# A change to a kernel

A Trainium2 kernel in raw Bass. Each change is traced through the code before it is run; then its result is given, and at the end why.

## The inputs

The reference program's inputs, by name, type and shape:

~~~text
L0_attn_x: float32 [8, 1024, 256]
L0_attn_Wq: float32 [256, 256]
L0_attn_Wk: float32 [256, 256]
L0_attn_Wv: float32 [256, 256]
L0_attn_Wo: float32 [256, 256]
L0_ffn_q_node_w: float32 [15, 256]
L0_ffn_q_node_b: float32 [15]
L0_ffn_q_w1: float32 [16, 256, 64]
L0_ffn_q_b1: float32 [16, 64]
L0_ffn_q_w2: float32 [16, 64, 256]
L0_ffn_q_b2: float32 [16, 256]
L0_ffn_k_node_w: float32 [15, 256]
L0_ffn_k_node_b: float32 [15]
L0_ffn_k_w1: float32 [16, 256, 64]
L0_ffn_k_b1: float32 [16, 64]
L0_ffn_k_w2: float32 [16, 64, 256]
L0_ffn_k_b2: float32 [16, 256]
L0_ffn_v_node_w: float32 [15, 256]
L0_ffn_v_node_b: float32 [15]
L0_ffn_v_w1: float32 [16, 256, 64]
L0_ffn_v_b1: float32 [16, 64]
L0_ffn_v_w2: float32 [16, 64, 256]
L0_ffn_v_b2: float32 [16, 256]
~~~

## The kernel

This version passes the check below. Parts that the changes do not touch are left out, as marked.

~~~python
from contextlib import ExitStack
import concourse.bass as bass
from concourse import mybir
from concourse.alu_op_type import AluOpType as ALU
ACT = mybir.ActivationFunctionType
F32 = mybir.dt.float32
F32R = mybir.dt.float32r
BF16 = mybir.dt.bfloat16
P = 128
LN_EPS = 1e-5
B, S, C = 8, 1024, 256
HEADS, DH = 16, 16
WIN = 64
# ... lines 14 to 16 left out
GH = 8
DV = DH + 1
XPAD = HALO + S + (P - HALO)
VT = XPAD // P
KPAD = HALO + S + HALO
STEPS = GH * QT
SPLIT_ROWS = 6 * DH
ROWS = SPLIT_ROWS + 3
NETS = 3
LEAVES, LEAF_W = 16, 64
NODES = LEAVES - 1
NODE_PAD = 16
NCOL = NETS * LEAVES
TILE = 256
N_TILES = (B * S + LEAVES * (TILE - 1)) // TILE
TAB = 48
OUT_ROWS = N_TILES * TILE
CLEAR = 8 * P
CLEARS = 12
# ... lines 36 to 42 stand in the diff
    0: ["V0", "V1", "V2", "R3", "V3", "V4", "S0", "q0", "q1", "k0", "k1", "d0", "T0", "T1", "K0", "X0", "X1"],
    1: ["O0", "O1", "O2", "O3", "X2", "X3", "R0", "q0", "q1", "k0", "k1", "d0", "T0", "T1", "R1", "R2"],
}
START = {
    0: [0, 4, 8, 12, 16, 20, 24, 28, 32, 36, 40, 44, 45, 49, 53, 57, 61],
    1: [0, 4, 8, 12, 16, 20, 24, 28, 32, 36, 40, 44, 45, 49, 53, 61],
}
MAX_AT = (18, 34, 50, 66)
PROJ = "qkd"
WIN_LAGS = (29, 31)
EXP_LAGS, EXP2_LAG = (30, 32), 33
BASE_LAG = 34
PV_LAGS = (34, 35, 36, 37)
TOTAL_LAG, PAIR_LAG = 38, 39
VALUES_AT = (24, 45)
SUM_COPY_AT = 61
OUTSIDE = -30000.0
# ... lines 60 to 66 stand in the diff
    u = 2 * b + g
    return {
        "T": 1 <= u <= 2 * B,
        "q": 0 <= u + 1 < 2 * B, "k": 0 <= u + 1 < 2 * B, "d": 0 <= u + 1 < 2 * B,
        "X": b + 1 < B,
        "V": 0 <= b < B, "S": 0 <= b < B,
        "O": 1 <= b <= B,
        "R": 1 <= b <= B if g == 1 else 2 <= b <= B + 1,
        "K": 2 <= b <= B + 1,
    }[name[0]]
def before(kinds, b, g, j):
    n = 0
    for bb in range(-1, B + 2):
        for gg in (0, 1):
            for jj, name in enumerate(JOBS[gg]):
                if (bb, gg, jj) >= (b, g, j):
                    return n
                if name[0] in kinds and present(name, bb, gg):
                    n += 1
    return n
ALL_JOBS = "TqkXVSORK"
SPLIT_JOBS = "TqkXR"
def wait(eng, sem, value):
    if isinstance(value, int) and value <= 0:
        return
    eng.wait_ge(sem, value)
def alone(eng):
    eng.nop(nofuse=True)
def reuse(s, banks):
    return banks if s >= banks else next(n for n in range(1, STEPS + 1) if (s - n) % STEPS % banks == s % banks)
def wait_alone(eng, sem, value):
    if not isinstance(value, int) or value > 0:
        eng.wait_ge(sem, value)
        alone(eng)
class Shared:
    def __init__(self, nc, ctx):
        def sb(name, shape, dt=F32):
            return ctx.enter_context(nc.sbuf_tensor(name, shape, dt))
        self.xs = [nc.dram_tensor(f"sorted_x{n}", (IN_ROWS, C), F32).ap() for n in range(NETS)]
        self.ident = sb("ident", [P, P])
        self.neg_half = sb("neg_half", [P, QT])
        self.slot = sb("slot", [P, B, QT * NETS], mybir.dt.int32)
# ... lines 109 to 111 left out
    def scatter(self, pool, b, n, t, done):
        where = self.slot[:, b, NETS * t + n:NETS * t + n + 1]
        pool.indirect_dma_start(self.xs[n][:, :], bass.IndirectOffsetOnAxis(ap=where, axis=0),
                                self.y[:, b % 2, t, :], None, bounds_check=IN_ROWS - 1).then_inc(done, 16)
def window_attention(nc, x, w_q, w_k, w_v, w_o, nets, x1, keep):
    with ExitStack() as ctx:
        def sb(name, shape, dt=F32):
            return ctx.enter_context(nc.sbuf_tensor(name, shape, dt))
        def psum(name, shape):
            return ctx.enter_context(nc.psum_tensor(name, shape, F32))
        def sem(name):
            return ctx.enter_context(nc.semaphore(name))
        ident, neg_half, y = keep.ident, keep.neg_half, keep.y
        slot, tile_leaf, xs = keep.slot, keep.tile_leaf, keep.xs
# ... lines 126 to 144 left out
        row_max = [sb(f"row_max{g}", [P, STEPS]) for g in (0, 1)]
# ... lines 146 to 164 left out
        level1 = sb("level1", [P, QT * NETS, 2], BF16)
        level2 = sb("level2", [P, QT * NETS, 4], BF16)
        level3 = sb("level3", [P, QT * NETS, 8], BF16)
        row = rest[:, 0:QT * NCOL].rearrange("p (t l) -> p t l", l=LEAVES)
        sel = sb("sel", [P, (QT + 1) * NETS, LEAVES], BF16)
        slot_f = sb("slot_f", [P, QT * NETS])
        slot_more = sb("slot_more", [P, QT * NETS])
        state = sb("state", [P, 7, NCOL])
        count, cap, room, base, into, owner = (state[:, i] for i in range(6))
        used = state[:, 6, 0:NETS]
        got = sb("got", [P, NCOL])
        over = sb("over", [P, NCOL])
        pages = sb("pages", [P, NETS, LEAVES])
        upto = [sb(f"upto{i}", [P, NETS, LEAVES]) for i in (0, 1)]
        first = sb("first", [P, NETS, LEAVES])
        fresh = sb("fresh", [P, NCOL])
# ... lines 181 to 186 stand in the diff
        zeros = sb("zeros", [P, 2 * C])
        beyond = go[:].rearrange("p t k -> p (t k)")
        earlier = sb("earlier", [P, P], BF16)
        all_ones = sb("all_ones", [P, P], BF16)
        stats = sb("stats", [P, QT, 6])
        mean_var = sb("mean_var", [P, QT, 2])
        var_eps = sb("var_eps", [P, QT])
        rstd = sb("rstd", [P, QT])
        p_diff = [psum(f"p_diff{i}", [P, 512]) for i in range(2)]
        p_half = [psum(f"p_half{i}", [P, 512]) for i in range(3)]
        p_win = psum("p_win", [P, 512])
        p_pv = psum("p_pv", [P, 512])
        p_max = p_win[0:2 * QT, 384:512]
        p_node = p_win[:, 0:2 * NETS * NODE_PAD]
        p_raw = p_half[0][:, 0:2 * NETS * NODE_PAD]
# ... lines 202 to 210 left out
        s_jdone = sem("job_results_out_of_the_bank")
# ... lines 212 to 230 left out
        s_win = sem("window_scores")
        s_e1 = sem("first_exp")
        s_ww = sem("window_weights")
        s_pv = sem("pv_done")
        s_tot = sem("totals")
        s_inv = sem("inverse")
        s_att = sem("attention_pair")
        s_vsum1 = sem("v_sum_copied")
        s_vwin = [sem(f"v_win_loaded{g}") for g in (0, 1)]
        s_stats = sem("stats_ready")
        s_mv = sem("mean_var_ready")
        s_veps = sem("var_eps_ready")
        s_rstd = sem("rstd_ready")
        s_nz = sem("routing_constants")
        s_leaf_id = sem("leaf_numbers")
# ... lines 246 to 251 stand in the diff
        s_nt = sem("nodes_transposed")
        s_nhi = sem("nodes_hi")
        s_nlo = sem("nodes_lo")
        s_rn = sem("node_scores")
        s_go = sem("decisions")
        s_tree = sem("tree_step")
        s_pick = sem("pick_step")
        s_slot = sem("slots")
        s_scat = [sem(f"x1_scattered{i}") for i in (0, 1)]
        s_norm = sem("x1_ready")
        s_store = sem("x1_stored")
        block = ctx.enter_context(nc.Block())
        def x_tiles(t, b):
            return t[bass.ds(b, 1), :, :].rearrange("o (t p) c -> p (o t) c", p=P)
        def batches(unit):
# ... lines 267 to 271 left out
        def jobs(b, g, step, lag):
            if step - lag in START[g]:
                j = START[g].index(step - lag)
                name = JOBS[g][j]
                if present(name, b, g):
                    yield j, name[0], int(name[1:])
        def maxima(b, g, step, lag):
            for age in (1, 0):
                w = 2 * b + g - age
                for i in range(4):
                    if 0 <= w < 2 * B and MAX_AT[i] + lag == step + STEPS * age:
                        yield w, i, 4 * w + i
        def heads_before(t):
            return min(max((t - WIN_LAGS[1] + QT - 1) // QT, 0), 2 * B * GH)
        def maxima_before(t):
            return min(max((t - MAX_AT[0] + 2 * QT - 1) // (2 * QT), 0), 8 * B)
        def nodes(b, g, step, lag):
            for age in (1, 0):
                w = 2 * b + g - age
                for i in range(4):
                    if w % 2 and 1 <= w // 2 <= B and NODES_AT[i] + lag == step + STEPS * age:
                        yield w // 2 - 1, i, 4 * (w // 2 - 1) + i
        def nodes_start(r, i):
            return STEPS * (2 * r + 3) + NODES_AT[i]
        def nodes_before(t):
# ... lines 297 to 307 stand in the diff
                if k >= 0 and k % SCATTER_EVERY == 0 and k // SCATTER_EVERY < NETS * QT:
                    yield r, k // SCATTER_EVERY // QT, k // SCATTER_EVERY % QT
        def late(b, g, step, lag):
            for age in (1, 0):
                w = 2 * b + g - age
                for h in range(GH):
                    if 0 <= w < 2 * B and QT * h + lag == step + STEPS * age:
                        yield w, w % 2, h
        @block.sync
        def _(sp):
            for i, w in enumerate((w_q, w_k, w_v, w_o)):
                sp.dma_start(w_raw[:, i], w.rearrange("(a p) n -> p a n", p=P)).then_inc(s_w, 16)
            def unit(b, g):
                u = 2 * b + g
                if g == 0 and b == -1:
# ... lines 323 to 338 left out
            def load_x(b):
                wait_alone(sp, s_jmm, before(ALL_JOBS, b, 0, 0))
# ... lines 341 to 346 left out
            def clear(n, k):
                wait_alone(sp, s_nz, 6)
                rows = xs[n][CLEAR * k:CLEAR * k + CLEAR, :].rearrange("(p i j) c -> p i (j c)", p=P, j=2)
                sp.dma_start(rows, zeros[:].unsqueeze(1).to_broadcast([P, CLEAR // P // 2, 2 * C])).then_inc(s_clear, 16)
# ... lines 351 to 355 left out
            def load_stack(b, g, h):
# ... lines 357 to 361 left out
                wait_alone(sp, s_diff, STEPS * u + QT * (h + 1))
                rows = slice(DH * h, DH * h + DH)
                half = SPLIT_ROWS // 2
                for parts, stack, cols in ((q_parts, q_stack, slice(0, S)),
# ... lines 366 to 369 left out
                    else:
                        sources = parts[rows, 0:1, :].to_broadcast([DH, 3, parts.shape[2]]), parts[rows, 1:4, :]
# ... lines 372 to 379 left out
        def _(pool):
# ... lines 381 to 388 left out
            const(nc.gpsimd.affine_select(out=ident[:], in_=ident[:], compare_op=ALU.not_equal, fill=1.0,
                                          base=0, pattern=[[-1, P]], channel_multiplier=1))
            const(nc.gpsimd.affine_select(out=outside[:], in_=outside[:], compare_op=ALU.is_ge, fill=OUTSIDE,
                                          base=0, pattern=[[-1, WIN]], channel_multiplier=1))
            pool.wait_ge(s_const, 4)
            const(nc.gpsimd.affine_select(out=outside[:], in_=outside[:], compare_op=ALU.is_ge, fill=OUTSIDE,
                                          base=WIN - 1, pattern=[[1, WIN]], channel_multiplier=-1))
# ... lines 396 to 424 left out
            nc.gpsimd.affine_select(out=earlier[:], in_=earlier[:], compare_op=ALU.is_ge, fill=0.0,
                                    base=-1, pattern=[[1, P]], channel_multiplier=-1).then_inc(s_nz, 1)
            nc.gpsimd.memset(zeros[:], 0.0).then_inc(s_nz, 1)
            def table(i):
                if i < LEAVES:
                    nc.gpsimd.memset(leaf_id[:, :, i:i + 1], float(i)).then_inc(s_leaf_id, 1)
            def unit(b, g):
                u = 2 * b + g
                for s in range(STEPS):
                    if b == 0:
                        table(STEPS * g + s)
# ... lines 436 to 443 left out
                    for j, kind, i in jobs(b, g, s, 3):
                        if kind in PROJ:
                            k = before(PROJ, b, g, j)
# ... lines 447 to 449 left out
                            if kind == "d":
                                pool.wait_ge(s_drest, before("d", b, g, j) + 1)
                            else:
                                pool.wait_ge(s_jdone, before(ALL_JOBS, b, g, j) + 1)
                            alone(pool)
                            nc.gpsimd.tensor_copy(parts[:, 2, cols], rest[:]).then_inc(s_mid, 1)
                            pool.wait_ge(s_mid, k + 1)
                            nc.gpsimd.tensor_tensor(parts[:, low, cols], rest[:], parts[:, 2, cols],
                                                    ALU.subtract).then_inc(s_parts, 1)
                            copy, of = (0, 1) if kind == "q" else (3, 2)
                            nc.gpsimd.tensor_copy(parts[:, copy, cols], parts[:, of, cols]).then_inc(s_twice, 1)
                    for w, o, h in late(b, g, s, PAIR_LAG):
                        if h % 2:
                            pair(b, g, w, h // 2)
                    for r, n, t in scatters(b, g, s):
# ... lines 465 to 475 stand in the diff
                alone(pool)
                nc.gpsimd.tensor_copy(m_parts[:, 1, :], m_rest[:]).then_inc(s_mmid, 1)
                pool.wait_ge(s_mmid, k + 1)
                nc.gpsimd.tensor_tensor(m_parts[:, 2, :], m_rest[:], m_parts[:, 1, :],
                                        ALU.subtract).then_inc(s_mparts, 1)
                pool.wait_ge(s_mparts, k + 1)
                wait(pool, s_win, GH * (w - 1) + 2 * i + 2)
                alone(pool)
                for part in range(3):
                    row = SPLIT_ROWS + part
                    pool.dma_start(q_stack[row:row + 1, 2 * i:2 * i + 2, :],
                                   m_parts[:, part, :]).then_inc(s_mrow, 16)
            def values(b, g):
                pool.wait_ge(s_jdone, before(ALL_JOBS, b, 0, JOBS[0].index("V4")) + 1)
                wait(pool, s_pv, GH * (2 * b + g - 1))
                alone(pool)
# ... lines 492 to 495 left out
            def pair(b, g, w, p):
                k = 4 * w + p
                pool.wait_ge(s_inv, k + 1)
                if p == 0:
                    wait(pool, s_jdone, before(ALL_JOBS, w // 2, w % 2, JOBS[w % 2].index("T1") + 1))
                t = total[:, p % 2].rearrange("p (a q) d -> p a q d", a=2)
                r = inv[:, p % 2].rearrange("p (a q) -> p a q", a=2).unsqueeze(3).to_broadcast([P, 2, QT, DH])
                dst = att[:, :, 32 * p:32 * p + 32].rearrange("p q (a d) -> p a q d", a=2)
                for a in (0, 1):
                    ins = nc.gpsimd.tensor_tensor(dst[:, a], t[:, a, :, 0:DH], r[:, a], ALU.mult)
                ins.then_inc(s_att, 1)
            def spread(b):
                pool.wait_ge(s_mv, QT * (b + 1))
                alone(pool)
                nc.gpsimd.tensor_scalar(var_eps[:], mean_var[:, :, 1], LN_EPS, None, ALU.add).then_inc(s_veps, 1)
# ... lines 511 to 516 left out
        def _(pe):
            pe.wait_ge(s_const, 3)
            def three(out, l_hi, l_lo, r_hi, r_lo, first, last):
                for n, (l, r) in enumerate(((l_hi, r_hi), (l_lo, r_hi), (l_hi, r_lo))):
                    ins = nc.tensor.matmul(out, l, r, start=first and n == 0, stop=last and n == 2)
                return ins
            def job(b, g, j, kind, i, part):
                u = 2 * b + g
                if part == 0:
                    wait(pe, s_jdone, before(ALL_JOBS, b, g, j))
                    if JOBS[g][j - 1] == "k1":
                        wait(pe, s_kdiff, before("k", b, g, j) // 2)
# ... lines 529 to 543 left out
                if kind == "K":
                    blocks = sel[:].rearrange("p (t n) l -> p t (n l)", n=NETS)
                    ranks = p_job[:, 0:(QT + 1) * NCOL].rearrange("p (t k) -> p t k", k=NCOL)
                    if part == 0:
                        nc.tensor.matmul(ranks, earlier[:], blocks, start=True, stop=False, skip_group_check=True)
                    for t in range(4 * part, 4 * part + 4):
                        ins = nc.tensor.matmul(ranks[:, t + 1:QT + 1], all_ones[:],
                                               blocks[:, t:t + 1].to_broadcast([P, QT - t, NCOL]),
# ... lines 552 to 557 left out
                if kind in "qk":
                    w, c = PROJ.index(kind), part
# ... lines 560 to 569 left out
                if kind == "S":
                    for t in range(VT // 3 * part, VT // 3 * part + VT // 3):
                        ins = nc.tensor.matmul(p_job[:, 0:C].rearrange("p (h d) -> p h d", d=DH),
                                               ones[:].to_broadcast([P, P]),
# ... lines 574 to 582 left out
            def unit(b, g):
# ... lines 584 to 597 left out
                for s in range(STEPS):
                    if cur:
                        if s == 0:
                            scores(u, g, 0, s_diff)
                        if s + 1 < STEPS:
# ... lines 603 to 605 left out
                        if s + 1 < STEPS:
# ... lines 607 to 623 left out
            def node_scores(r, i, k):
                pe.wait_ge(s_jdone, before(ALL_JOBS, *route_job(r, i)) + 1)
# ... lines 626 to 633 left out
            def max_transpose(w, i, k):
                pe.wait_ge(s_max, STEPS * w + 2 * QT * (i + 1))
                wait(pe, s_e1, 2 * heads_before(2 * QT * k + MAX_AT[0]))
                alone(pe)
                nc.tensor.transpose(p_max, row_max[w % 2][:, 2 * QT * i:2 * QT * i + 2 * QT],
                                    ident[:]).then_inc(s_mt, 1)
            def scores(u, g, s, which):
                h, q = s // QT, s % QT
                k = STEPS * u + s
# ... lines 643 to 654 left out
            def window_scores(w, o, h, half):
# ... lines 656 to 662 left out
                nc.tensor.matmul(p_win[:].rearrange("p (i j) -> p i j", j=WIN), ident_b[:],
                                 outside[:].unsqueeze(1).to_broadcast([P, NBLK // 2, WIN]),
                                 start=True, stop=False, skip_group_check=True)
                edge = slice((512 - WIN) * half, (512 - WIN) * half + WIN)
                nc.tensor.matmul(p_win[:, edge], ident_b[:], pads[:, half:half + 1].to_broadcast([P, WIN]),
# ... lines 668 to 677 left out
            def minus_blocks(w, o, h):
# ... lines 679 to 681 left out
                nc.tensor.matmul(p_pv[:, 0:2 * QT * DV].rearrange("p (i d) -> p i d", d=DV),
                                 neg_one[:].to_broadcast([P, P]), v_win[o][:, :, h, :], start=True, stop=False,
# ... lines 684 to 703 left out
        def _(act):
# ... lines 705 to 707 left out
            def job(b, g, j, kind, i):
                u = 2 * b + g
                if kind == "d":
                    act.wait_ge(s_kdiff, before("d", b, g, j) + 1)
                    nc.scalar.activation(d_parts[:, 0, :], k_diff, ACT.Copy).then_inc(s_dhi, 1)
                    return
                act.wait_ge(s_jmm, before(ALL_JOBS, b, g, j) + 1)
# ... lines 715 to 732 left out
                if kind == "V":
# ... lines 734 to 737 left out
                    nc.scalar.activation(
                        v_tiles[:, 2 * i:2 * i + n, :, 0:DH],
                        p_job[:, 0:C * n].rearrange("p (t h d) -> p t h d", d=DH, h=HEADS),
                        ACT.Copy).then_inc(s_jdone, 1)
            def unit(b, g):
# ... lines 743 to 747 left out
                for s in range(STEPS):
                    if cur:
                        k = STEPS * u + s
# ... lines 751 to 776 left out
        def _(dve):
# ... lines 778 to 781 left out
            nc.vector.memset(v_sum[0][:, :, DH:DV], float(S))
            nc.vector.memset(sel[:, QT * NETS:, :], 0.0).then_inc(s_tree, 1)
            nc.vector.memset(state[:], 0.0).then_inc(s_state, 1)
            for w in range(4):
                dve.wait_ge(s_whi, w + 1)
                nc.vector.tensor_tensor(w_lo[:, w], w_raw[:, w], w_hi[:, w].bitcast(F32),
                                        ALU.subtract).then_inc(s_wlo, 1)
            def job(b, g, j, kind, i):
                u = 2 * b + g
                if kind == "d":
                    dve.wait_ge(s_dhi, before("d", b, g, j) + 1)
                    dve.wait_ge(s_parts, before(PROJ, b, g, j))
                    nc.vector.tensor_tensor(rest[:], k_diff, d_parts[:, 0, :], ALU.subtract).then_inc(s_drest, 1)
                elif kind in SPLIT_JOBS:
                    dve.wait_ge(s_jact, before(SPLIT_JOBS, b, g, j) + 1)
                else:
                    dve.wait_ge(s_jmm, before(ALL_JOBS, b, g, j) + 1)
                if kind == "T":
                    nc.vector.tensor_tensor(at_lo[:, 1 - g, 512 * i:512 * i + 512], p_job[:],
                                            at_hi[:, 1 - g, 512 * i:512 * i + 512].bitcast(F32),
                                            ALU.subtract).then_inc(s_jdone, 1)
                if kind == "R":
                    nc.vector.tensor_tensor(rt_lo[:], p_job[:].rearrange("p (c n) -> p c n", c=2),
                                            rt_hi[:].bitcast(F32), ALU.subtract).then_inc(s_jdone, 1)
                if kind == "K":
# ... lines 807 to 812 stand in the diff
                                            room.unsqueeze(1).to_broadcast([P, QT, NCOL]), ALU.is_ge).then_inc(s_pick, 1)
                    nc.vector.tensor_tensor(row.rearrange("p (t n) l -> p t (n l)", n=NETS), ranks,
                                            into.unsqueeze(1).to_broadcast([P, QT, NCOL]), ALU.add).then_inc(s_jdone, 1)
                if kind == "X":
                    at = HALO + 512 * (i % 2)
                    nc.vector.tensor_tensor(xt_lo[:, i // 2, at:at + 512], p_job[:],
                                            xt_hi[:, i // 2, at:at + 512].bitcast(F32),
                                            ALU.subtract).then_inc(s_jdone, 1)
                if kind in "qk":
                    if kind == "k" and i == 0:
                        dve.wait_ge(s_kfirst, before("d", b, g, j) + 1)
                    wait(dve, s_parts, before(PROJ, b, g, j))
                    parts = {"q": q_parts, "k": k_parts}[kind]
                    nc.vector.tensor_tensor(rest[:], p_job[:], parts[:, int(kind == "q"), 512 * i:512 * i + 512],
                                            ALU.subtract).then_inc(s_jdone, 1)
                    if kind == "k" and i == 1:
                        nc.vector.tensor_tensor(k_diff, k_diff, p_job[:], ALU.subtract).then_inc(s_kdiff, 1)
                if kind == "S":
                    wait(dve, s_vsum1, b)
                    nc.vector.tensor_copy(v_sum[0][:, :, 0:DH],
                                          p_job[:, 0:C].rearrange("p (h d) -> p h d", d=DH)).then_inc(s_jdone, 1)
                if kind == "O":
                    if i == 0:
                        dve.wait_ge(s_xres, 16 * b)
                    nc.vector.tensor_tensor(y[:, (b - 1) % 2, 2 * i:2 * i + 2].rearrange("p t c -> p (t c)"), p_job[:],
                                            y[:, (b - 1) % 2, 2 * i:2 * i + 2].rearrange("p t c -> p (t c)"),
                                            ALU.add).then_inc(s_jdone, 1)
            def number_pages():
                dve.wait_ge(s_nz, 5)
                nc.vector.tensor_reduce(page_no[:], earlier[:], mybir.AxisListType.X, ALU.add).then_inc(s_state, 1)
                dve.wait_ge(s_state, 2)
                nc.vector.tensor_scalar(page_no[:], page_no[:], -1.0, float(P - 1),
                                        ALU.mult, ALU.add).then_inc(s_state, 1)
            def nodes_low():
                dve.wait_ge(s_small, 16 * 2 * NETS)
                nc.vector.tensor_scalar(node_b[:], node_b[:], -1.0, None, ALU.mult)
                dve.wait_ge(s_nhi, 1)
                nc.vector.tensor_tensor(node_lo[:].rearrange("p c n -> p (c n)"), p_raw,
                                        node_hi[:].rearrange("p c n -> p (c n)").bitcast(F32),
                                        ALU.subtract).then_inc(s_nlo, 1)
            def decide(r, i, k):
                dve.wait_ge(s_rn, k + 1)
                dve.wait_ge(s_tree, 1 + TREE * r)
                wait(dve, s_place, PLACE * r)
                nc.vector.tensor_tensor(
                    go[:, 2 * NETS * i:2 * NETS * i + 2 * NETS].rearrange("p (t n) k -> p t (n k)", n=NETS),
                    p_node.rearrange("p (t k) -> p t k", t=2),
                    node_b[:].rearrange("p n k -> p (n k)").unsqueeze(1).to_broadcast([P, 2, NETS * NODE_PAD]),
                    ALU.is_ge).then_inc(s_go, 1)
            def tree(r, k):
                first = 1 + TREE * r
                if k == 0:
                    dve.wait_ge(s_go, 4 * (r + 1))
                    nc.vector.tensor_copy(level1[:, :, 1:2], go[:, :, 0:1]).then_inc(s_tree, 1)
                    nc.vector.tensor_scalar(level1[:, :, 0:1], go[:, :, 0:1], -1.0, 1.0,
                                            ALU.mult, ALU.add).then_inc(s_tree, 1)
                    return
                parent, nodes_of, child = ((level1[:], slice(1, 3), level2[:]), (level2[:], slice(3, 7), level3[:]),
                                           (level3[:], slice(7, 15), sel[:, 0:QT * NETS, :]))[(k - 1) // 2]
                dve.wait_ge(s_tree, first + 1 + k)
                if k % 2:
                    nc.vector.tensor_tensor(child[:, :, 1::2], parent, go[:, :, nodes_of], ALU.mult).then_inc(s_tree, 1)
                else:
# ... lines 876 to 962 stand in the diff
            def row_mean_var(b, q):
                dve.wait_ge(s_stats, QT * (b - 1) + q + 1)
                alone(dve)
                nc.vector.bn_aggr(mean_var[:, q], stats[:, q]).then_inc(s_mv, 1)
            def normalise(b, q):
                dve.wait_ge(s_rstd, b + 1)
                nc.vector.tensor_scalar(y[:, b % 2, q], y[:, b % 2, q], mean_var[:, q, 0:1], rstd[:, q:q + 1],
                                        ALU.subtract, ALU.mult).then_inc(s_norm, 1)
            def unit(b, g):
                cur = 0 <= b < B
                u = 2 * b + g
                if u == 0:
                    nodes_low()
                    number_pages()
                for s in range(STEPS):
                    h, q = s // QT, s % QT
                    if cur:
                        k = STEPS * u + s
                        dve.wait_ge(s_above, k + 1)
                        dve.wait_ge(s_half, k + 1)
                        alone(dve)
                        nc.vector.tensor_tensor_reduce(
                            out=above[:, s % 4], in0=p_half[s % 3][:], in1=above[:, s % 4], scale=1.0, scalar=-3.0e38,
                            op0=ALU.add, op1=ALU.max, accum_out=row_max[g][:, s:s + 1]).then_inc(s_max, 1)
                    if g == 1 and 1 <= b <= B and NORM_FIRST <= s < NORM_FIRST + QT:
                        normalise(b - 1, s - NORM_FIRST)
                    for w, i, k in maxima(b, g, s, 1):
                        dve.wait_ge(s_mhi, k + 1)
                        wait(dve, s_mparts, k)
                        nc.vector.scalar_tensor_tensor(m_rest[:], p_max, -1.0, m_parts[:, 0, :],
                                                       ALU.mult, ALU.subtract).then_inc(s_mrest, 1)
# ... lines 994 to 1009 left out
                    if g == 0 and 2 <= b <= B + 1 and TREE_AT <= s < TREE_AT + TREE - 1:
                        tree(b - 2, s - TREE_AT)
# ... lines 1012 to 1021 left out
            def totals(b, w, o, h):
# ... lines 1023 to 1026 left out
                if h == 0 and o == 0:
                    dve.wait_ge(s_jdone, before(ALL_JOBS, w // 2, 0, JOBS[0].index("S0")) + 1)
# ... lines 1029 to 1031 left out
                for n in (0, 1):
                    rows = slice(64 * n, 64 * n + 64)
                    ins = nc.vector.tensor_tensor(total[rows, h // 2 % 2, QT * (h % 2):QT * (h % 2) + QT, :],
                                                  bank[rows, :, n, :],
                                                  v_sum[o][rows, h, :].unsqueeze(1).to_broadcast([64, QT, DV]),
                                                  ALU.add)
                ins.then_inc(s_tot, 1)
            batches(unit)
            dve.wait_ge(s_place, PLACE * B)
            nc.vector.tensor_reduce(page_leaf[:], owner.rearrange("p (n l) -> p n l", n=NETS),
                                    mybir.AxisListType.X, ALU.add).then_inc(s_owned, 1)
# ... lines 1043 to 1056 left out
def leaf_attention(nc, x1, nets, out, keep):
    with ExitStack() as ctx:
        def sb(name, shape, dt=F32):
            return ctx.enter_context(nc.sbuf_tensor(name, shape, dt))
        def psum(name, shape):
            return ctx.enter_context(nc.psum_tensor(name, shape, F32))
        def sem(name):
            return ctx.enter_context(nc.semaphore(name))
# ... lines 1065 to 1074 left out
        w1 = [at(f"w1_{i}", arena + SLOT * i, [P, LEAVES, 5, LEAF_W], F32R) for i in (0, 1)]
        w2 = [at(f"w2_{i}", arena + SLOT * i + 20480, [P, 2, LEAVES, C], F32R) for i in (0, 1)]
        b2 = [at(f"b2_{i}", arena + SLOT * i + 53248, [P, LEAVES * C]) for i in (0, 1)]
# ... lines 1078 to 1091 left out
        tile_leaf, place = keep.tile_leaf, keep.slot
        ones_r = sb("ones_r", [P, TILE], F32R)
        b1_hi = sb("b1_hi", [P, 4, LEAF_W], F32R)
        xt2_hi = at("tile_t_hi", batch_arena + 16384, [P, 2, 2, TILE], F32R)
        xt2_lo = at("tile_t_lo", batch_arena + 20480, [P, 2, 2, TILE], F32R)
        w1s = at("w1_tile", batch_arena + 24576, [P, 2, 5, LEAF_W], F32R)
        hid = at("hid", batch_arena + 29696, [P, 2, TILE], F32R)
# ... lines 1099 to 1112 left out
        p_hid = [p_pair[0][:, 512 * i:512 * i + TILE] for i in (0, 1)]
# ... lines 1114 to 1162 left out
        def loaded(eng, table, first, count, top_value):
            _, values = nc.values_load_multi_w_load_instructions(
                table[0:1, first:first + count], [eng], min_val=0, max_val=top_value,
                skip_runtime_bounds_check_because="the tables are clamped to these bounds where they are made")
            return values
        def leaf_of(eng, values, n, i):
            if i % GROUP == 0:
                values[n] = loaded(eng, tile_leaf[:, n], i, GROUP, LEAVES - 1)
# ... lines 1171 to 1177 left out
        def weight_transfer(eng, n, k):
# ... lines 1179 to 1182 left out
            elif k < 4:
                r = 32 * (k - 2)
                dst, src = w1[s][r:r + 1, :, 4, :].bitcast(F32), c1.unsqueeze(0)
# ... lines 1186 to 1216 left out
        def value_halves(g):
            b, k = g // QT, g % QT
            at = (5, 7) if b == 0 else (3, 5)
            return [at.index(k)] if b + 1 < B and k in at else []
        def job_part(b, r):
            net, i = r // 4, r % 4
            return net, 2 * i, slice(TILE * i, TILE * i + TILE)
        @block.sync
        def _(sp):
# ... lines 1226 to 1228 left out
            for j in range(LAST):
                if j < LAST:
# ... lines 1231 to 1234 left out
                    sp.dma_start(xr[:, j % X_TILES], xs[n][TILE * i:TILE * i + TILE, :]
# ... lines 1236 to 1251 left out
        def _(pool):
# ... lines 1253 to 1274 left out
            for g in range(STEPS2):
# ... lines 1276 to 1283 left out
                alone(pool)
                nc.gpsimd.tensor_scalar(var_eps[:, g % 2:g % 2 + 1], mean_var[:, g % 2, 1:2], LN_EPS, None,
                                        ALU.add).then_inc(s_veps, 1)
# ... lines 1287 to 1290 left out
        def _(pe):
            def three(out_, l_hi, l_lo, r_hi, r_lo, first, last):
                for n, (l, r) in enumerate(((l_hi, r_hi), (l_lo, r_hi), (l_hi, r_lo))):
                    ins = nc.tensor.matmul(out_, l, r, start=first and n == 0, stop=last and n == 2)
                return ins
            leaves = {}
            def tile_transposes(j):
                pe.wait_ge(s_xl[j % X_TILES], 16 * (j // X_TILES + 1))
                wait(pe, s_flo, j - 1)
                for c in (0, 1):
                    for t in (0, 1):
                        ins = nc.tensor.transpose(p_one[j % 2][:, TILE * c + P * t:TILE * c + P * t + P],
# ... lines 1303 to 1330 left out
            def qk_transposes(b, r):
# ... lines 1332 to 1336 left out
                for c in (0, 1):
                    for t in (0, 1):
                        ins = nc.tensor.transpose(p_qk[:, TILE * c + P * t:TILE * c + P * t + P],
# ... lines 1340 to 1398 left out
        def _(act):
# ... lines 1400 to 1422 left out
            def stage(j):
# ... lines 1424 to 1426 left out
                flat = w1[n % 2][:].rearrange("p l k h -> p (l k h)").bitcast(F32)
                src = flat[:, bass.ds(leaf * (5 * LEAF_W), 5 * LEAF_W)]
# ... lines 1429 to 1449 left out
            def store(j):
                n, i = ITEMS[j]
                act.wait_ge(s_ev, j + 1)
                act.dma_start(ys[n][TILE * i:TILE * i + TILE, :].rearrange("(p j) c -> p j c", p=P),
# ... lines 1454 to 1501 left out
        def _(dve):
            dve.wait_ge(s_set, SETUP)
            nc.vector.memset(ones_r[:].bitcast(F32), 1.0).then_inc(s_ones, 1)
            def piece(n, k):
                dve.wait_ge(s_whi[n], k + 1)
                hi, lo = weight_piece(n, k)
                nc.vector.tensor_tensor(lo, lo.bitcast(F32), hi.bitcast(F32), ALU.subtract).then_inc(s_wlo[n], 1)
                if k < 4:
                    ls = slice(4 * k, 4 * k + 4)
                    dve.wait_ge(s_bhi[n], 2 * k + 2)
                    nc.vector.tensor_tensor(w1[n % 2][32:33, ls, 4, :], w1[n % 2][32:33, ls, 4, :].bitcast(F32),
                                            b1_hi[32:33].bitcast(F32), ALU.subtract).then_inc(s_blo[n], 1)
# ... lines 1514 to 1516 left out
            def tile_lo(j):
                dve.wait_ge(s_fhi, j + 1)
                nc.vector.tensor_tensor(xt2_lo[:, j % 2].rearrange("p c n -> p (c n)"), p_one[j % 2][:],
                                        xt2_hi[:, j % 2].rearrange("p c n -> p (c n)").bitcast(F32),
                                        ALU.subtract).then_inc(s_flo, 1)
            def hidden(j):
                dve.wait_ge(s_hhi, j + 1)
                rows = slice(0, LEAF_W)
                nc.vector.scalar_tensor_tensor(hid[LEAF_W:P, j % 2], p_hid[j % 2][rows], 0.0,
                                               hid[rows, j % 2].bitcast(F32), ALU.max,
                                               ALU.subtract).then_inc(s_hlo, 1)
            def evacuate(j):
# ... lines 1529 to 1534 left out
                nc.vector.tensor_tensor(yo[:, j % 3], p_y[j % 2].rearrange("p (t c) -> p t c", t=2),
                                        b2[n % 2][:, bass.ds(leaf * C, C)].unsqueeze(1).to_broadcast([P, 2, C]),
                                        ALU.add).then_inc(s_ev, 1)
            def qk_part(b, r):
                net, _, cols = job_part(b, r)
                dve.wait_ge(s_qhi, QK_JOBS * b + r + 1)
                nc.vector.tensor_tensor(qk_lo[b % 2][:, net, :, cols], p_qk[:].rearrange("p (c n) -> p c n", c=2),
                                        qk_hi[b % 2][:, net, :, cols].bitcast(F32), ALU.subtract).then_inc(s_qlo, 1)
            def val_part(b, half):
                dve.wait_ge(s_vhi, 2 * b + half + 1)
                ts = slice(4 * half, 4 * half + 4)
                nc.vector.tensor_tensor(val_lo[b % 2][:, ts], raw[b % 2][:, 2, ts], val_hi[b % 2][:, ts].bitcast(F32),
                                        ALU.subtract).then_inc(s_vlo, 1)
# ... lines 1548 to 1560 left out
            def normalise(g):
                dve.wait_ge(s_rstd, g + 1)
                nc.vector.tensor_scalar(y[:, g % 4], y[:, g % 4], mean_var[:, g % 2, 0:1], rstd[:, g % 2:g % 2 + 1],
                                        ALU.subtract, ALU.mult).then_inc(s_norm, 1)
            for g in range(STEPS2 + 3):
# ... lines 1566 to 1569 left out
                if g < STEPS2:
# ... lines 1571 to 1574 left out
                    nc.vector.tensor_scalar(neg_top[:, g % 2:g % 2 + 1], top[:, g % 2:g % 2 + 1],
                                            -(C ** -0.5), None, ALU.mult).then_inc(s_ntop, 1)
                if 1 <= g <= STEPS2:
                    for j in (0, 1):
# ... lines 1579 to 1581 left out
                        nc.vector.tensor_tensor(lo, p_one[j][:], hi.bitcast(F32), ALU.subtract).then_inc(s_plo, 1)
# ... lines 1583 to 1589 left out
                if 2 <= g < STEPS2 + 2:
# ... lines 1591 to 1594 left out
                    nc.vector.scalar_tensor_tensor(y[:, q % 4], p_out[:, 0:C], inv_mass[:, q % 2:q % 2 + 1],
                                                   y[:, q % 4], ALU.mult, ALU.add).then_inc(s_y, 1)
# ... lines 1597 to 1599 left out
                    alone(dve)
# ... lines 1601 to 1623 left out
~~~

## The check

Each version is built for the chip and then run in the instruction-level simulator with its race detector on. The run must end, and the outputs must be finite and agree with the reference within bounds. A version can fail by a data race, a semaphore race, a deadlock, NaN or inf, wrong values, a read of memory that it has not written, or a refusal by the build. The simulator fills memory that was never written with NaN and refuses most reads of bytes that still belong to an earlier tile.

## Change 1, to the kernel above

~~~diff
--- before.py
+++ after.py
@@ -36,7 +36,8 @@
 IN_ROWS = CLEARS * CLEAR
 TREE = 8
 PICK = 2
-PLACE = 35
+PLACE = 10
+PAGE = 30
 SETUP = 3
 PIECES = 6
 JOBS = {
@@ -60,7 +61,8 @@
 STATS_LAGS = 3, 4, 5
 SPREAD_AT, NORM_FIRST = 18, 20
 NODES_AT = (42, 58, 74, 90)
-TREE_AT, PLACE_AT, SCATTER_AT, SCATTER_EVERY = 27, 56, 82, 4
+TREE_AT, PLACE_AT, SCATTER_AT, SCATTER_EVERY = 27, 56, 74, 4
+PLACE_STEPS = [0, 1, 2, 13, 14, 15, 17, 65, 66, 67]
 STACK_INC = 16 * 6
 CONSTANTS = 19
 def present(name, b, g):
@@ -181,6 +183,7 @@
         more = sb("more", [P, NCOL])
         step_a = sb("step_a", [P, NCOL])
         step_b = sb("step_b", [P, NCOL])
+        step_c = sb("step_c", [P, NCOL])
         leaf_id = sb("leaf_id", [P, NETS, LEAVES])
         page_no = sb("page_no", [P, 1])
         page_leaf = sb("page_leaf", [P, NETS])
@@ -246,6 +249,7 @@
         s_clear = sem("pages_cleared")
         s_state = sem("state_cleared")
         s_place = sem("place_step")
+        s_page = sem("page_step")
         s_owned = sem("page_leaf_ready")
         s_lt = sem("page_leaf_transposed")
         s_small = sem("nodes_loaded")
@@ -297,11 +301,18 @@
             return len([r for r in range(B) for i in range(4) if nodes_start(r, i) < t])
         def route_job(r, i):
             return (r + 1, 1, JOBS[1].index(f"R{i}")) if i < 3 else (r + 2, 0, JOBS[0].index("R3"))
+        def paging(b, g, step):
+            for r in range(B):
+                now = STEPS * (2 * b + g - 2 * (r + 2)) + step - PLACE_AT
+                for k in range(PAGE):
+                    if k // 2 == now:
+                        yield r, k
         def placing(b, g, step):
             for r in range(B):
-                k = STEPS * (2 * b + g - 2 * (r + 2)) + step - PLACE_AT
-                if 0 <= k < PLACE:
-                    yield r, k
+                now = STEPS * (2 * b + g - 2 * (r + 2)) + step - PLACE_AT
+                for k in range(PLACE):
+                    if PLACE_STEPS[k] == now:
+                        yield r, k
         def scatters(b, g, step):
             for r in range(B - 1):
                 k = STEPS * (2 * b + g - 2 * (r + 2)) + step - SCATTER_AT
@@ -465,11 +476,68 @@
                         pool.wait_ge(s_slot, r + 1)
                         pool.wait_ge(s_clear, 16 * NETS * CLEARS)
                         keep.scatter(pool, r, n, t, s_scat[r % 2])
+                    for r, k in paging(b, g, s):
+                        new_pages(r, k)
                     if s == SUM_COPY_AT and g == 0 and 0 <= b < B:
                         pool.wait_ge(s_jdone, before(ALL_JOBS, b, 0, JOBS[0].index("S0")) + 1)
                         wait(pool, s_tot, 2 * GH * b)
                         alone(pool)
                         nc.gpsimd.tensor_copy(v_sum[1][:], v_sum[0][:, GH:HEADS, :]).then_inc(s_vsum1, 1)
+            def new_pages(r, k):
+                pages_, first_ = (t[:].rearrange("p n l -> p (n l)") for t in (pages, first))
+                if k == 0:
+                    pool.wait_ge(s_state, 1)
+                    pool.wait_ge(s_pick, PICK * r + 1)
+                    wait(pool, s_place, PLACE * r)
+                else:
+                    pool.wait_ge(s_page, PAGE * r + k)
+                alone(pool)
+                if k == 0:
+                    nc.gpsimd.tensor_tensor(over[:], got[:], room, ALU.subtract).then_inc(s_page, 1)
+                if k == 1:
+                    nc.gpsimd.tensor_scalar(pages_, over[:], 0.0, None, ALU.is_gt).then_inc(s_page, 1)
+                if k in (2, 4, 6):
+                    nc.gpsimd.tensor_scalar(step_a[:], over[:], float(TILE * k // 2), None, ALU.is_gt).then_inc(s_page, 1)
+                if k in (3, 5, 7):
+                    nc.gpsimd.tensor_tensor(pages_, pages_, step_a[:], ALU.add).then_inc(s_page, 1)
+                if 8 <= k < 16:
+                    by = 1 << (k - 8) // 2
+                    of = pages if k < 10 else upto[(k - 10) // 2 % 2]
+                    to = upto[(k - 8) // 2 % 2]
+                    if k % 2 == 0:
+                        nc.gpsimd.tensor_copy(to[:, :, 0:by], of[:, :, 0:by]).then_inc(s_page, 1)
+                    else:
+                        nc.gpsimd.tensor_tensor(to[:, :, by:], of[:, :, by:], of[:, :, 0:LEAVES - by],
+                                                ALU.add).then_inc(s_page, 1)
+                if k == 16:
+                    nc.gpsimd.tensor_tensor(first[:], upto[1][:], pages[:], ALU.subtract).then_inc(s_page, 1)
+                if k == 17:
+                    nc.gpsimd.tensor_tensor(first[:], first[:], used.unsqueeze(2).to_broadcast([P, NETS, LEAVES]),
+                                            ALU.add).then_inc(s_page, 1)
+                if k == 18:
+                    nc.gpsimd.tensor_tensor(used, used, upto[1][:, :, LEAVES - 1], ALU.add).then_inc(s_page, 1)
+                if k == 19:
+                    nc.gpsimd.tensor_scalar(fresh[:], first_, float(TILE), None, ALU.mult).then_inc(s_page, 1)
+                if k == 20:
+                    nc.gpsimd.tensor_tensor(fresh[:], fresh[:], cap, ALU.subtract).then_inc(s_page, 1)
+                if k == 21:
+                    nc.gpsimd.tensor_tensor(more[:], fresh[:], base, ALU.subtract).then_inc(s_page, 1)
+                if k == 22:
+                    nc.gpsimd.tensor_scalar(step_a[:], pages_, 0.0, None, ALU.is_gt).then_inc(s_page, 1)
+                if k == 23:
+                    nc.gpsimd.tensor_tensor(step_a[:], step_a[:], more[:], ALU.mult).then_inc(s_page, 1)
+                if k == 24:
+                    nc.gpsimd.tensor_tensor(base, base, step_a[:], ALU.add).then_inc(s_page, 1)
+                if k == 25:
+                    nc.gpsimd.tensor_scalar(step_a[:], pages_, float(TILE), None, ALU.mult).then_inc(s_page, 1)
+                if k == 26:
+                    nc.gpsimd.tensor_tensor(cap, cap, step_a[:], ALU.add).then_inc(s_page, 1)
+                if k == 27:
+                    nc.gpsimd.tensor_tensor(count, count, got[:], ALU.add).then_inc(s_page, 1)
+                if k == 28:
+                    nc.gpsimd.tensor_tensor(room, cap, count, ALU.subtract).then_inc(s_page, 1)
+                if k == 29:
+                    nc.gpsimd.tensor_tensor(into, count, base, ALU.add).then_inc(s_page, 1)
             def max_rows(w, i, k):
                 pool.wait_ge(s_mrest, k + 1)
                 wait(pool, s_mrow, 48 * k)
@@ -807,6 +875,7 @@
                     r = b - 2
                     wait(dve, s_parts, before(PROJ, b, g, j))
                     wait(dve, s_place, PLACE * r)
+                    wait(dve, s_page, PAGE * r)
                     ranks = p_job[:, 0:QT * NCOL].rearrange("p (t k) -> p t k", k=NCOL)
                     nc.vector.tensor_copy(got[:], p_job[:, QT * NCOL:(QT + 1) * NCOL]).then_inc(s_pick, 1)
                     nc.vector.tensor_tensor(beyond.rearrange("p (t k) -> p t k", k=NCOL), ranks,
@@ -876,87 +945,44 @@
                     nc.vector.tensor_tensor(child[:, :, 0::2], parent, child[:, :, 1::2],
                                             ALU.subtract).then_inc(s_tree, 1)
             def place(r, k):
-                flat = [t[:].rearrange("p n l -> p (n l)") for t in (pages, first)]
+                pages_, first_ = (t[:].rearrange("p n l -> p (n l)") for t in (pages, first))
                 chosen = sel[:, 0:QT * NETS, :]
                 if k == 0:
                     dve.wait_ge(s_pick, PICK * (r + 1))
-                    dve.wait_ge(s_state, 3)
-                    dve.wait_ge(s_leaf_id, LEAVES)
                     dve.wait_ge(s_jdone, before(ALL_JOBS, r + 2, 0, JOBS[0].index("K0")) + 1)
-                else:
-                    dve.wait_ge(s_place, PLACE * r + k)
-                if k == 0:
-                    nc.vector.tensor_tensor(over[:], got[:], room, ALU.subtract).then_inc(s_place, 1)
+                    nc.vector.tensor_tensor(row, row, chosen, ALU.mult).then_inc(s_place, 1)
+                    return
+                dve.wait_ge(s_place, PLACE * r + k)
                 if k == 1:
-                    nc.vector.tensor_scalar(flat[0], over[:], 0.0, None, ALU.is_gt).then_inc(s_place, 1)
-                if 2 <= k < 5:
-                    nc.vector.scalar_tensor_tensor(flat[0], over[:], float(TILE * (k - 1)), flat[0],
-                                                   ALU.is_gt, ALU.add).then_inc(s_place, 1)
-                if 5 <= k < 13:
-                    by = 1 << (k - 5) // 2
-                    of = pages if k < 7 else upto[(k - 7) // 2 % 2]
-                    to = upto[(k - 5) // 2 % 2]
-                    if k % 2:
-                        nc.vector.tensor_copy(to[:, :, 0:by], of[:, :, 0:by]).then_inc(s_place, 1)
-                    else:
-                        nc.vector.tensor_tensor(to[:, :, by:], of[:, :, by:], of[:, :, 0:LEAVES - by],
-                                                ALU.add).then_inc(s_place, 1)
-                if k == 13:
-                    nc.vector.tensor_tensor(first[:], upto[1][:], pages[:], ALU.subtract).then_inc(s_place, 1)
-                if k == 14:
-                    nc.vector.tensor_tensor(first[:], first[:], used.unsqueeze(2).to_broadcast([P, NETS, LEAVES]),
-                                            ALU.add).then_inc(s_place, 1)
-                if k == 15:
-                    nc.vector.tensor_tensor(used, used, upto[1][:, :, LEAVES - 1], ALU.add).then_inc(s_place, 1)
-                if k == 16:
-                    nc.vector.scalar_tensor_tensor(fresh[:], flat[1], float(TILE), cap,
-                                                   ALU.mult, ALU.subtract).then_inc(s_place, 1)
-                if k == 17:
-                    nc.vector.tensor_tensor(more[:], fresh[:], base, ALU.subtract).then_inc(s_place, 1)
-                if k == 18:
-                    nc.vector.tensor_tensor(row, row, chosen, ALU.mult).then_inc(s_place, 1)
-                if k == 19:
                     nc.vector.tensor_reduce(slot_f[:], row, mybir.AxisListType.X, ALU.add).then_inc(s_place, 1)
-                if k == 20:
+                if k == 2:
                     nc.vector.tensor_tensor(beyond, beyond, chosen.rearrange("p t l -> p (t l)"),
                                             ALU.mult).then_inc(s_place, 1)
-                if k == 21:
+                if k == 3:
+                    dve.wait_ge(s_page, PAGE * r + 22)
                     nc.vector.tensor_tensor(row.rearrange("p (t n) l -> p t (n l)", n=NETS),
                                             beyond.rearrange("p (t k) -> p t k", k=NCOL),
                                             more[:].unsqueeze(1).to_broadcast([P, QT, NCOL]), ALU.mult).then_inc(s_place, 1)
-                if k == 22:
+                if k == 4:
                     nc.vector.tensor_reduce(slot_more[:], row, mybir.AxisListType.X, ALU.add).then_inc(s_place, 1)
-                if k == 23:
+                if k == 5:
                     nc.vector.tensor_tensor(slot_f[:], slot_f[:], slot_more[:], ALU.add).then_inc(s_place, 1)
-                if k == 24:
-                    nc.vector.tensor_scalar(step_a[:], flat[0], 0.0, None, ALU.is_gt).then_inc(s_place, 1)
-                if k == 25:
-                    nc.vector.scalar_tensor_tensor(cap, flat[0], float(TILE), cap,
-                                                   ALU.mult, ALU.add).then_inc(s_place, 1)
-                if k == 26:
-                    nc.vector.tensor_tensor(count, count, got[:], ALU.add).then_inc(s_place, 1)
-                if k == 27:
-                    nc.vector.tensor_tensor(room, cap, count, ALU.subtract).then_inc(s_place, 1)
-                if k == 28:
-                    nc.vector.tensor_tensor(step_a[:], step_a[:], more[:], ALU.mult).then_inc(s_place, 1)
-                if k == 29:
-                    nc.vector.tensor_tensor(base, base, step_a[:], ALU.add).then_inc(s_place, 1)
-                if k == 30:
-                    nc.vector.tensor_tensor(into, count, base, ALU.add).then_inc(s_place, 1)
-                if k == 31:
-                    nc.vector.scalar_tensor_tensor(step_b[:], flat[1], page_no[:, 0:1], flat[0],
+                if k == 6:
+                    nc.vector.tensor_copy(slot[:, r, :], slot_f[:]).then_inc(s_slot, 1)
+                    dve.wait_ge(s_page, PAGE * (r + 1))
+                    dve.wait_ge(s_state, 3)
+                    dve.wait_ge(s_leaf_id, LEAVES)
+                    nc.vector.scalar_tensor_tensor(step_b[:], first_, page_no[:, 0:1], pages_,
                                                    ALU.subtract, ALU.add).then_inc(s_place, 1)
-                if k == 32:
-                    nc.vector.scalar_tensor_tensor(step_a[:], flat[1], page_no[:, 0:1],
+                if k == 7:
+                    nc.vector.scalar_tensor_tensor(step_c[:], first_, page_no[:, 0:1],
                                                    leaf_id[:].rearrange("p n l -> p (n l)"),
                                                    ALU.is_le, ALU.mult).then_inc(s_place, 1)
-                if k == 33:
-                    nc.vector.scalar_tensor_tensor(step_a[:], step_b[:], 0.0, step_a[:],
+                if k == 8:
+                    nc.vector.scalar_tensor_tensor(step_c[:], step_b[:], 0.0, step_c[:],
                                                    ALU.is_gt, ALU.mult).then_inc(s_place, 1)
-                if k == 34:
-                    nc.vector.tensor_tensor(owner, owner, step_a[:], ALU.add).then_inc(s_place, 1)
-                if k == 24:
-                    nc.vector.tensor_copy(slot[:, r, :], slot_f[:]).then_inc(s_slot, 1)
+                if k == 9:
+                    nc.vector.tensor_tensor(owner, owner, step_c[:], ALU.add).then_inc(s_place, 1)
             def row_stats(b, g, j, q):
                 dve.wait_ge(s_jdone, before(ALL_JOBS, b, g, j) + 1)
                 nc.vector.bn_stats(stats[:, q], y[:, (b - 1) % 2, q]).then_inc(s_stats, 1)
~~~

### Trace

1. The diff in order.
- Constants: `PLACE` 35 to 10, new `PAGE = 30`, `SCATTER_AT` 82 to 74, new `PLACE_STEPS`.
- New SBUF `step_c` `[P, NCOL]`, 48 F32; new semaphore `s_page`.
- New `paging` generator; `placing` follows `PLACE_STEPS`.
- Pool: `new_pages`, 30 steps over `over, pages, upto, first, fresh, more, step_a, used, base, cap, count, room, into`.
- DVE job K: extra wait `s_page >= PAGE * r`.
- DVE `place`: ten steps on `row, slot_f, beyond, slot_more, slot, step_b, step_c, owner`.

2. Step geometry. S = 1024 and P = 128 give QT = 8 tiles, so `STEPS = GH * QT` = 64, which fits the last START entry, 61. A unit is u = 2b + g with s from 0 to 63.

3. Paging times. `now = STEPS * (2 * b + g - 2 * (r + 2)) + step - PLACE_AT`, and k runs when k // 2 == now. For r = 0, k = 0 and 1 run at u = 4, s = 56; k = 14 and 15 at s = 63; k = 28 and 29 at u = 5, s = 6. `s_page` rises once per k, to 30. Each k > 0 waits `PAGE * r + k`, so Pool-to-Pool chains are ordered by semaphore.

4. Operands of Pool. All are SBUF: `got` is a copy of the PSUM ranks made by DVE, and `room`, `cap` and `base` are slices of `state`. No PSUM operand reaches GpSimd, so its PSUM ban is kept. `float(TILE * k // 2)` gives 256, 512, 768 for k = 2, 4, 6, equal to the old `TILE * (k - 1)` for 1 to 3. `state` is cleared before Pool reads it: `pool.wait_ge(s_state, 1)`.

5. Arithmetic of the prefix sum. k = 8..15 use by = 1, 2, 4, 8 and destinations upto0, upto1, upto0, upto1, with `of` = pages, then upto0, upto1, upto0. Step 16 reads `upto[1]`. This matches the old sequence. `fresh`, `more`, `base`, `cap`, `count`, `room` and `into` also keep their formulas; `base` gets `step_a * more` before `step_a` is reused at k = 25.

6. Does Pool overwrite `room` while DVE job K reads it? Pool k = 0 waits `PICK * r + 1`, which covers only the `got` copy. The `is_ge` that reads `room` raises the second `s_pick`, and the add that reads `into` raises `s_jdone`. Pool writes them at k = 28 and 29 with only `s_page` waits. In middle batches, Pool's `pair` at s = 63 waits `s_inv`, whose producer is left out, and later DVE results such as `s_mrest` also help. For r = 6 and 7 (b = 8, 9), no head remains between s = 56 and the next unit's s = 6, so no printed wait orders these accesses. A race is possible late in the run; left-out Pool lines could close it.

7. Other shared bytes. `more` is written at Pool k = 21 and read by DVE k = 3 after `PAGE * r + 22`: closed. `pages` and `first` are read at DVE k = 6 and 7 after `PAGE * (r + 1)`. Pool's next batch waits `PLACE * r` before rewriting them: closed. `got` is rewritten after `wait(dve, s_page, PAGE * r)`, covering Pool's k = 27 read. `step_c` is written at k = 7 before k = 8 reads it, with the `s_place` wait between.

8. DVE place times for r = 0, from `PLACE_STEPS[k] == now`: k = 0, 1, 2 at u = 4, s = 56, 57, 58; k = 3, 4, 5 at 56 + 13, 14, 15 = 69, 70, 71, so u = 5, s = 5, 6, 7; k = 6 at 73, so u = 5, s = 9. k = 7, 8, 9 have now = 65, 66, 67, so total 121, 122, 123: u = 5, s = 57, 58, 59. After k = 6, `s_place` = 7; it reaches 10 only at u = 5, s = 59.

9. Who waits for the full `PLACE` count in between? `decide` has `wait(dve, s_place, PLACE * r)` and is unchanged. In `nodes`, w is odd and r = w // 2 - 1. Batch r = 1 gives w = 5; i = 0 is yielded where `NODES_AT[i] + lag == step + STEPS * age`: u = 5, s = 42 + lag. There it waits `s_place >= 10`.

10. The lag of the DVE call is left out. Can it be large enough to put `decide(1, 0)` after s = 59? `tree(r, 0)` runs on DVE at s = 27 of b = r + 2, g = 0, and waits `s_go >= 4 * (r + 1)`. The fourth `decide` of that batch runs at 90 + lag from unit 2r + 3, which is s = 26 + lag of unit 2r + 4, the same unit as the tree. In the passing version that decide must stand in DVE's program no later than the tree's wait, so lag is at most 1. Hence `decide(1, 0)` stands at u = 5, s = 42 or 43.

11. Consequence. DVE reaches u = 5, s about 43, with `s_place` = 7 and waits for 10. The three missing increments are attached to DVE instructions 14 or more steps later in the same stream. All `s_place` increments printed are in `place`, on DVE. A wait stops the engine's own in-order stream, so it never ends.

12. Comparison with the old numbers: 35 consecutive steps from 56 end at total 90, which is u = 5, s = 26, before 42. The old wait closed; the postponed owner steps broke it. The need behind the wait is the reuse of `go` through `beyond`, last read at k = 3, but the threshold still counts all ten steps.

13. Scatter at 74: `slot` is copied at total 73 and Pool waits `s_slot >= r + 1`. DVE's k = 6 waits for Pool's k = 29, issued at total 70, before that scatter. No second cycle is found there.

14. Weighing. The DVE self-wait occurs at batch r = 1, certain on every schedule. The possible `room`/`into` race with no printed closing wait belongs to r = 6 and 7, which the run never reaches. The forecast is a deadlock, with DVE stopped in `decide(1, 0)`.

Verdict before the run: it deadlocks (chance of passing: 4 in 100).

### Result

The version deadlocked.

~~~text
DeadlockException: Deadlock detected!
simulate(): machine quiescent with 41 timeline(s) still parked — deadlock:
  core 0 I-18084: parked on SemWait { wait: SyncWait { sync_type: semaphore, id: 134, ant_name: Some("window_scores_first_half"), wait_mode: sem_ge_imm, wait_value: Some(43), wait_reg: None }, receive_overhead_ns: 4 }
  core 0 I-23274: parked on SemWait { wait: SyncWait { sync_type: semaphore, id: 153, ant_name: Some("place_step"), wait_mode: sem_ge_imm, wait_value: Some(10), wait_reg: None }, receive_overhead_ns: 7 }
  core 0 I-2352: parked on SemWait { wait: SyncWait { sync_type: semaphore, id: 112, ant_name: Some("difference_rest"), wait_mode: sem_ge_imm, wait_value: Some(7), wait_reg: None }, receive_overhead_ns: 8 }
  core 0 I-665: parked on SemWait { wait: SyncWait { sync_type: semaphore, id: 114, ant_name: Some("proj_parts"), wait_mode: sem_ge_imm, wait_value: Some(35), wait_reg: None }, receive_overhead_ns: 0 }
  core 0 I-8667: parked on SemWait { wait: SyncWait { sync_type: semaphore, id: 162, ant_name: Some("decisions"), wait_mode: sem_ge_imm, wait_value: Some(5), wait_reg: None }, receive_overhead_ns: 29 }
[cut]
~~~

## Trying a fix

Steps 9 to 11 found it: the `place_step` wait for 10 is `decide(1, 0)`; the printed message is cut. Only four increments cover `go` through k = 3, so the wait must count those. Step 6's unguarded `room` and `into` writes get `PLACE * r + 1` as well.

~~~diff
--- before.py
+++ after.py
@@ -492,4 +492,6 @@
                 else:
                     pool.wait_ge(s_page, PAGE * r + k)
+                    if k == 28:
+                        pool.wait_ge(s_place, PLACE * r + 1)
                 alone(pool)
                 if k == 0:
@@ -923,5 +925,5 @@
                 dve.wait_ge(s_rn, k + 1)
                 dve.wait_ge(s_tree, 1 + TREE * r)
-                wait(dve, s_place, PLACE * r)
+                wait(dve, s_place, PLACE * (r - 1) + 4)
                 nc.vector.tensor_tensor(
                     go[:, 2 * NETS * i:2 * NETS * i + 2 * NETS].rearrange("p (t n) k -> p t (n k)", n=NETS),
~~~

For r = 1 `decide` needs 4 and `s_place` already stands at 7; for r = 0 the value is negative and skipped. Pool's new wait names `place` k = 0, which waits for both job K readers and stands at total 56, before 70, and needs no page step of its own batch, so no cycle arises. Uncounted increments follow the counted ones. The remaining risk is a second fault in left-out Pool lines or in the late batches, which the deadlock hid. Chance of passing: 82 in 100.

The patched version passed the check.

The run confirms that the two waits together pass; it tested neither hunk alone and the patched version was not run on a chip. The `decide` hunk cures the deadlock and gives up nothing of the change. The Pool wait holds k = 28 until `place` k = 0; whether left-out lines made it unnecessary is open. Moving the three owner steps to totals 74 to 76 could mend the deadlock instead.

## Why change 1 failed

An engine cannot pass a wait to reach its own later increment. This follows from the code's single DVE stream and from the Trainium skill's PSUM page, which gives VectorE a strict FIFO queue. Before the change, 35 consecutive steps from 56 ended at total 90, step 26 of unit 5, so the full count was complete before `decide`. A chip would hang too (not run).

The trace in hindsight. The forecast was right. Steps 8 to 11 decided it, and they hold. The failing run settles the left-out lag of step 10 as far as needed: a wait for `place_step` at 10 was parked, and so was one for `decisions` at 5, the count that `decide(1, 0)` makes. Step 2's QT = 8 rests on a left-out definition.

Step 6's doubt over `room` and `into` is not settled by the failing run, which stopped first, nor by the passing one. The patched version does not have that gap: Pool's k = 28 waits for `place` k = 0, which itself waits for both `s_pick` increments and the `s_jdone` of job K0, so for the read of `room` and the read of `into`.

To carry over. When a chain of counted steps is split and its tail postponed, recompute every old wait on the full count. Where the waiting engine itself makes the counted increments, all of them must stand before the wait in its stream. If one does not, lower the wait to the step that last touches the protected buffer, or move the tail ahead of the wait.
